# A change to a kernel

A Trainium2 kernel in raw Bass for eight cores. Each change is traced through the code before it is run; then its result is given, and at the end why.

## The inputs

From the reference program:

~~~python
kernel_name = 'mk_seq_preln_d1_jaxref_1024_ed2715'
def setup_inputs(seed: int = 0):
    np.random.seed(seed)
    _w = jnp.asarray
    def _L0_attn_setup():
        import jax, jax.numpy as jnp
        import numpy as np
        B, S, E, H = (2, 2048, 1024, 16)
        D = E // H
        key = jax.random.key(seed)
        ks = jax.random.split(key, 8)
        hidden_states = jax.random.normal(ks[0], (B, S, E), dtype=jnp.float32)
        Wq = jax.random.normal(ks[1], (E, E), dtype=jnp.float32) * 0.02
        Wk = jax.random.normal(ks[2], (E, E), dtype=jnp.float32) * 0.02
        Wv = jax.random.normal(ks[3], (E, E), dtype=jnp.float32) * 0.02
        bq = jnp.zeros((E,), jnp.float32)
        bk = jnp.zeros((E,), jnp.float32)
        bv = jnp.zeros((E,), jnp.float32)
        eye = jnp.eye(E, dtype=jnp.float32)
        Wfq = eye + jax.random.normal(ks[4], (E, E), dtype=jnp.float32) * 0.02
        Wfk = eye + jax.random.normal(ks[5], (E, E), dtype=jnp.float32) * 0.02
        bfq = jnp.zeros((E,), jnp.float32)
        bfk = jnp.zeros((E,), jnp.float32)
        return dict(hidden_states=hidden_states, Wq=Wq, bq=bq, Wk=Wk, bk=bk, Wv=Wv, bv=bv, Wfq=Wfq, bfq=bfq, Wfk=Wfk, bfk=bfk)
    _L0_attn_in = _L0_attn_setup()
    def _L0_ffn_setup():
        import jax, jax.numpy as jnp
        import numpy as np
        HIDDEN = 1024
        INNER = 4096
        def _weight_quant(w):
            scale = 1.0 / jnp.clip(jnp.mean(jnp.abs(w)), 1e-05)
            wq = jnp.clip(jnp.round(w * scale), -1.0, 1.0) / scale
            return w + jax.lax.stop_gradient(wq - w)
        def _act_quant(x):
            scale = 127.0 / jnp.clip(jnp.max(jnp.abs(x), axis=-1, keepdims=True), 1e-05)
            xq = jnp.clip(jnp.round(x * scale), -128.0, 127.0) / scale
            return x + jax.lax.stop_gradient(xq - x)
        def _bitlinear(x, w):
            return jnp.einsum('bsi,oi->bso', _act_quant(x), _weight_quant(w))
        key = jax.random.key(seed)
        k0, k1, k2, k3 = jax.random.split(key, 4)
        x = jax.random.normal(k0, (4, 2048, HIDDEN), dtype=jnp.float32)
        w_gate = jax.random.normal(k1, (INNER, HIDDEN), dtype=jnp.float32) / np.sqrt(HIDDEN)
        w_up = jax.random.normal(k2, (INNER, HIDDEN), dtype=jnp.float32) / np.sqrt(HIDDEN)
        w_down = jax.random.normal(k3, (HIDDEN, INNER), dtype=jnp.float32) / np.sqrt(INNER)
        return {'x': x, 'w_gate': w_gate, 'w_up': w_up, 'w_down': w_down}
    _L0_ffn_in = _L0_ffn_setup()
    _d = {
        "L0_attn_hidden_states": _L0_attn_in["hidden_states"],
        "L0_attn_Wq": _L0_attn_in["Wq"],
        "L0_attn_bq": _L0_attn_in["bq"],
        "L0_attn_Wk": _L0_attn_in["Wk"],
        "L0_attn_bk": _L0_attn_in["bk"],
        "L0_attn_Wv": _L0_attn_in["Wv"],
        "L0_attn_bv": _L0_attn_in["bv"],
        "L0_attn_Wfq": _L0_attn_in["Wfq"],
        "L0_attn_bfq": _L0_attn_in["bfq"],
        "L0_attn_Wfk": _L0_attn_in["Wfk"],
        "L0_attn_bfk": _L0_attn_in["bfk"],
        "L0_ffn_w_gate": _L0_ffn_in["w_gate"],
        "L0_ffn_w_up": _L0_ffn_in["w_up"],
        "L0_ffn_w_down": _L0_ffn_in["w_down"],
    }
    _x0 = _d["L0_attn_hidden_states"]
    _d["L0_attn_hidden_states"] = jax.random.normal(jax.random.fold_in(jax.random.key(seed), 1), (4, 4096, 1024), dtype=_x0.dtype)
    del _x0
    return _d
~~~

## The kernel

This version passes the check below. Parts that the changes do not touch are left out, as marked.

~~~python
import numpy as np
import ml_dtypes
import concourse.bass as bass
import concourse.mybir as mybir
from concourse.bass_utils import run_bass_kernel_spmd
from contextlib import ExitStack
F32 = mybir.dt.float32
F16 = mybir.dt.float16
BF16 = mybir.dt.bfloat16
I32 = mybir.dt.int32
F8 = mybir.dt.float8e4
AX = mybir.AxisListType.X
# ... lines 13 to 16 left out
CH = D // 128
# ... lines 18 to 21 left out
TQ = 16
# ... lines 23 to 27 left out
NE = 8
# ... lines 29 to 33 left out
NPRE = 3
LAG = 3
AD = 5
FD = 4
# ... lines 38 to 41 left out
    def wait_ge(self, name, value):
        if value <= self.met.get(name, 0):
            return
        self.met[name] = value
        if self.held:
            self.e.wait_ge(*self.held)
        self.held = (self.sems[name], value)
    def put(self, inst, done=None, by=1):
        if self.held:
            inst.wait_op(self.held[0], self.held[1], "sem-ge")
            self.held = None
        if done:
            inst.then_inc(self.sems[done], by)
        return inst
    def tick(self, inst, own):
        self.put(inst, own)
        self.n += 1
        return self.n
    def after(self, own, n):
        self.wait_ge(own, n)
SEMS = """
ids idh b8 bfk bfq bv dX0 dX1 dX2 dX3 dF4 dF5
dS0 dS1 dS2 dS3 dS4 dS5 dS6 dS7 dW0 dW1 dW2 dW3
dR013 dR014 dR015 dR113 dR114 dR115 dE0 dE1 dE2 dE3 dE4 dL0 dL1 dA dB0 dB1
dH0 dH1 dG00 dG01 dG02 dG10 dG11 dG12 dY0 dY1 dY2 dY3 dY4 dY5 dXone dYone
XT V CK BK K KV Q CQ MN ctx AT G U down
# ... lines 68 to 74 stand in the diff
                   dynamic_dma_scratch_size=1024)
    def ext(name, shape, dt=F32):
        return nc.dram_tensor(name, shape, dt, kind="ExternalInput")
    x_own, x_oth = ext("x_own", [NQ, D]), ext("x_oth", [NQ, D])
    w_in = {n: ext(n, [D, D]) for n in ("wk", "wfkT", "wvT", "wq", "wfqT")}
    bk8, bq8 = ext("bk8", [128, CH]), ext("bq8", [128, CH])
    b_in = {n: ext(n, [D]) for n in ("bfk", "bfq", "bv")}
    wg_in, wu_in = ext("wgT", [D, DI]), ext("wuT", [D, DI])
    wd_in = ext("wdT", [DI, D])
    id_b, id_h = ext("id_b", [128, 128], BF16), ext("id_h", [128, 128], F16)
    y_out = nc.dram_tensor("y", [NQ, D], F32, kind="ExternalOutput")
    s_eq = nc.dram_tensor("s_eq", [TQ * D, 128], BF16, kind="Internal")
    s_aq = nc.dram_tensor("s_aq", [TQ * D, 128], BF16, kind="Internal")
    s_hq = nc.dram_tensor("s_hq", [TQ * DI, 128], BF16, kind="Internal")
    top = [1152]
    def region(size):
# ... lines 91 to 135 left out
    vrb = [sb(f"vrb{k}", D, F32, o) for k, o in enumerate(
# ... lines 137 to 141 left out
    xTs = [sb(f"xT{k}", D, BF16, o) for k, o in enumerate(
        [rXT, rXT + 2048, rXT + 4096, rXT + 6144, rXT + 8192, rXT + 10240,
         rHQ, rHQ + 2048])]
    eqs = [sb(f"eq{k}", D, BF16, o) for k, o in enumerate(
# ... lines 146 to 186 left out
    def xh_of(i):
        return xhs[i % 2 if i < NE else 0]
    def xT_of(i):
        return xTs[i if i < NE else (i - NE) % 5]
# ... lines 191 to 194 left out
    S = {n: st.enter_context(nc.semaphore(n)) for n in SEMS}
# ... lines 196 to 209 left out
                w_in["wk"].ap()[h * 512:(h + 1) * 512,
                                b * 256:(b + 1) * 256]
                .rearrange("(j p) c -> p j c", p=128),
                lambda s: s.rearrange("p (j c) -> p j c", c=256),
                wnat3[:, 4 * h:4 * h + 4, b * 256:(b + 1) * 256])
    pieces = [rows("wvT", j, wv) for j in range(CH)]
    pieces += [rows("wfkT", j, wfT) for j in range(CH)]
    pieces += [block(b, h) for b in range(4) for h in range(2)]
    for j in range(CH):
        pieces += [rows("wq", j, wnat), rows("wfqT", j, wfT)]
    NC = len(pieces)
    NV = 24
    piece_no = {(c[0], c[1]): n for n, c in enumerate(pieces)}
    EARLY = (NV, NV + 1, NV + 2, NV + 4)
    def slot_of(n):
# ... lines 225 to 234 stand in the diff
    def unit_src(w, u):
        if w < 2:
            c, h = u // 2, u % 2
            return WI[w].ap()[c * 128:(c + 1) * 128, h * 2048:(h + 1) * 2048]
        return wd_in.ap()[u * 256:(u + 1) * 256, :].rearrange(
            "(c p) i -> p c i", p=128)
    def unit_dst(w, u):
        return (wg8, wu8, wd8)[w][:, u * 2048:(u + 1) * 2048]
    kept = list(range(16 - NRET, 16))
    rest = list(range(16 - NRET))
    units = [(1, 1, u) for u in rest + kept] + [(1, 0, u) for u in rest]
    units += [(2, 1, u) for u in kept] + [(1, 0, u) for u in kept]
    own = [(2, 1, u) for u in rest] + [(2, 0, u) for u in kept + rest]
    for u in range(NP1):
        own[4 * u + 3:4 * u + 3] = [(1, 2, u)]
    units += own
    NA = len(units)
    units += [(1, 2, u) for u in range(NP1, 16)] + [(2, 2, u) for u in range(16)]
    unit_no = {k: n for n, k in enumerate(units)}
    NU = len(units)
    cq_slot = {5 + m: m for m in range(9)}
    slot_q = {i: i - TQ for i in range(TQ, TKV - DEFER)}
    late_q = list(range(TQ - DEFER, TQ))
# ... lines 258 to 276 stand in the diff
    wslot_of, k = [], 0
    for n, (p_, w, u) in enumerate(units):
        if w < 2 and u in kept:
            wslot_of.append(None)
        else:
            if n == NA:
                k = 0
            wslot_of.append(k % (NWST if n < NA else NWF))
            k += 1
    prev_in_slot, loaded = {}, {}
    for n, s in enumerate(wslot_of):
        if s is None:
            loaded[n] = (f"dR{units[n][1]}{units[n][2]}", 16)
        else:
            same = [m for m in range(n) if wslot_of[m] == s]
# ... lines 292 to 295 left out
    scaled = {n: sum(1 for m in range(n + 1) if units[m][0] == 2)
              for n in range(NU)}
    order_of_scale = {1: 1, 0: 2, 2: 3}
    def wslot(n):
        s = wslot_of[n]
        if s is None:
            k = units[n][2] - 16 + NRET
            return keep[units[n][1]][:, k * 2048:(k + 1) * 2048]
        return wst[:, s * 2048:(s + 1) * 2048]
    def start_unit(q, n):
        p_, w, u = units[n]
        dst = wslot(n)
        if w == 2:
            dst = dst.rearrange("p (c i) -> p c i", i=D)
        if wslot_of[n] is None:
            if w == 0:
                q.wait_ge("BK", 2)
# ... lines 313 to 318 stand in the diff
    seq = [("V", i) for i in range(4, NE)] + [("CK", m) for m in range(CH)]
    seq += ["BK", ("K", 0), ("K", 1)]
    for i in range(TKV):
        if i >= NE:
            seq.append(("V", i))
        if i in slot_q:
            seq.append(("Q", slot_q[i]))
        if i in cq_slot:
            seq.append(("CQ", cq_slot[i]))
        if i == TKV - 1:
            seq.append(("Q", late_q[0]))
        elif i:
            seq.append(("K", i + 1))
    seq.append(("Q", late_q[1]))
    seq.append(("Q", late_q[2]))
    bank_of = {k: n % 2 for n, k in enumerate(seq)}
    bank_of["Q", late_q[3]], bank_of["Q", late_q[4]] = 0, 2
    def raw_done(i):
        return ("VRv", 1) if i == 2 else ("VRa", i + 1 if i < 2 else i)
# ... lines 338 to 358 left out
    def aq_done(t):
        return f"dB{t % 2}", 16 * ((t - AD) // 2 + 1)
    def eld_done(t):
        return f"dL{t % 2}", 16 * (t // 2 + 1)
    def ctx_bank(t, part):
        return KB[part] if t <= FD + 1 else (KB[0], T, KB[0])[part]
    def downs(t):
        return () if t < FD else range(FD - LAG + 1) if t == FD else (t - LAG,)
    lg1 = lg[:, D:2 * D]
    lq_at = {t: lg1 for t in range(TQ - DEFER + 1)}
    lq_at[late_q[1]] = lg[:, 0:D]
    lq_at[late_q[2]] = hmid[:, 2 * D:3 * D]
    lq_at[late_q[3]] = lg1
    lq_at[late_q[4]] = hmid[:, 3 * D:4 * D]
    def xsrc(i):
        t, src = (i, x_oth) if i < TQ else (i - TQ, x_own)
        return src.ap()[t * 128:(t + 1) * 128, :]
    def tensor(e):
# ... lines 377 to 387 stand in the diff
                                    start=(c == 0), stop=(c == CH - 1)),
                           key[0] if h == 1 and c == CH - 1 else None)
        def x_lhs(i):
            x = xT_of(i)
            return lambda c: x[:, c * 128:c * 128 + 128]
        def col_lhs(m):
            return lambda c: wnat[:, c * D + m * 128:c * D + m * 128 + 128]
        def bias_sum(k, b):
            pe.wait_ge("bsum", CH * (k + 1))
            pe.wait_ge(*free[b])
            for h in range(2):
                pe.put(e.matmul(AB[b][:, 512 * h:512 * h + 512], ones[...],
                                bacc[:, 512 * h:512 * h + 512], start=True,
                                stop=True), "BK" if h else None)
        def transposes(i, out):
# ... lines 403 to 408 left out
        def v4(i, j):
            pe.wait_ge("XTe", i + 1)
            pe.wait_ge(*cast_of("wvT", j))
            for h in range(2):
                pe.put(e.matmul(
                    ps[:, 1024 * i + 512 * h:1024 * i + 512 * h + 512],
                    xT_of(i)[:, j * 128:j * 128 + 128],
                    wv[:, j * D + 512 * h:j * D + 512 * h + 512],
                    start=(j == 0), stop=(j == CH - 1)),
                    "V" if h == 1 and j == CH - 1 else None)
        def xt(i):
            pe.wait_ge(*t_free[0])
            transposes(i, Tb)
            t_free[0] = ("XTe", i + 1)
        def kv(i):
            s = i % 2
            pe.wait_ge("VRv", 1)
            pe.wait_ge(*raw_done(3))
            pe.wait_ge("VC", i + 1)
            for pr in range(NPAIR):
                pe.put(e.matmul(
                    KB[pr // 3][:, PSTR * (pr % 3):PSTR * (pr % 3) + 129],
                    ek[:, s * D + pr * 128:s * D + pr * 128 + 128],
                    vst[:, s * 1040 + pr * PSTR:s * 1040 + pr * PSTR + 129],
                    start=(i == 0 and pr % 3 == 0),
                    stop=(i == TKV - 1 and pr in (2, 5, 7))),
                    "KV" if pr == NPAIR - 1 else None)
        def k_(i):
            pe.wait_ge("XTe", i + 1)
# ... lines 438 to 447 stand in the diff
        def mean(w):
            pe.wait_ge("msum", order_of_scale[w])
            pe.wait_ge(*t_free[0])
            pe.put(e.matmul(T[:, 0:1], ones[...], msum[:, w:w + 1], start=True,
                            stop=True), "MN")
            t_free[0] = ("mean", order_of_scale[w])
        x_in = [9.9, 12.9, 16.3, 21.1]
        w_in_at = [9.8, 11.4, 14.6, 16.2, 19.4, 21.0, 22.6, 24.2]
        order4 = [(x_in[i] - 1.4, i, -1) for i in range(4)]
        order4 += [(max(x_in[i], w_in_at[j]), i, j) for i in range(4)
                   for j in range(CH)]
# ... lines 459 to 471 stand in the diff
            for j in (2 * (m // 2), 2 * (m // 2) + 1):
                pe.wait_ge(*cast_of("wk", j))
            product(("CK", m), col_lhs(m), wfT, cke_done(m))
        bias_sum(0, bank_of["BK"])
        free[bank_of["BK"]] = ("BKe", 1)
        k_(0)
        k_(1)
        for i in range(TKV):
            if i == NE:
                kv(i - 1)
            if i >= NE:
                v_(i)
            if i in slot_q:
                q_(slot_q[i])
            if i in cq_slot:
                m = cq_slot[i]
# ... lines 488 to 493 stand in the diff
                    free[bank_of["CQ", m]] = ("CQe", m + 1)
            if i in mean_at:
                mean(mean_at[i])
            if i == TKV - 1:
                q_(late_q[0])
            elif i:
                k_(i + 1)
            if i >= NE:
                kv(i)
            elif i:
                kv(i - 1)
            if NE <= i + 2 < TKV:
                xt(i + 2)
        q_(late_q[1])
        def ctx(t, part, bank):
# ... lines 509 to 512 left out
            for k, pr in enumerate(prs):
# ... lines 514 to 519 left out
        def aq_transposes(t):
            pe.wait_ge(*t_free[0])
            pe.wait_ge("idh", 16)
            pe.wait_ge("aq16", t + 1)
            for c in range(CH):
                pe.put(e.transpose(Th[:, c * 128:(c + 1) * 128],
                                   aq16[:, c * 128:(c + 1) * 128], identh[...]),
                       "AT" if c == CH - 1 else None)
            t_free[0] = ("aqT", t + 1)
        def down(t, h):
            if t:
                pe.wait_ge("y", 2 * (t - 1) + h + 1)
            else:
                pe.wait_ge("cm", 3 * (FD + 1) + 2 + h)
# ... lines 534 to 555 left out
        aq_transposes(0)
        ctx(1, 0, KB[0])
        for t in range(TQ):
            if 0 < t <= FD:
                pe.wait_ge("cm", 3 * t + 3)
                for k in range(3):
                    ctx(t + 1, k, KB[k])
            for oc in range(8):
                b = oc % 2
                k = 8 * t + oc
                if k < 2:
                    pe.wait_ge("TQ", late_q[3] + 1)
                else:
                    pe.wait_ge("silu", k - 1)
                if t < AD:
                    pe.wait_ge("aqT", t + 1)
                else:
# ... lines 573 to 584 stand in the diff
                        pe.wait_ge("TQ", late_q[4] + 1)
                        ctx(t + 1, 1, KB[1])
                        ctx(t + 1, 2, KB[2])
                    else:
                        pe.wait_ge("cm", 3 * t + 3)
                        ctx(t + 1, 0, KB[0])
                        pe.wait_ge(*t_free[0])
                        ctx(t + 1, 1, T)
                        t_free[0] = ("cm", 3 * (t + 1) + 2)
# ... lines 594 to 601 stand in the diff
        for t in range(TQ - LAG, TQ):
            down(t, 0)
            down(t, 1)
    def sync(e):
        sp = Queue(e, S)
        def load(sem, out, in_):
            sp.put(e.dma_start(out, in_), sem, 16)
        def load_x(i):
            if i >= 4:
                sp.wait_ge("XH", i - 3)
            load(x_done(i)[0], xr[:, (i % 4) * D:(i % 4 + 1) * D], xsrc(i))
        def load_bias(n, dst):
            load(n, dst[...], b_in[n].ap().rearrange("(a d) -> a d", a=1)
                 .broadcast_to([128, D]))
        def load_piece(n):
            if n >= 8:
                sp.wait_ge(*cast_at[n - 8])
            load(f"dS{n % 8}", pieces[n][3](slot_of(n)), pieces[n][2])
# ... lines 620 to 630 left out
        for i in range(4, NE):
# ... lines 632 to 635 left out
        for n in range(8, NV):
# ... lines 637 to 640 left out
        for n in range(NV, NV + 8):
            load_piece(n)
        def load_xf(t):
# ... lines 644 to 647 left out
            elif k < 4:
                sp.wait_ge("XH", TKV - 3 + k)
            elif k < NXF:
# ... lines 651 to 654 left out
        for i in range(TKV):
            if i < 2:
                for n in range(NV + 8 + 4 * i, NV + 12 + 4 * i):
# ... lines 658 to 660 left out
            if i == NE:
# ... lines 662 to 666 left out
            elif i >= TKV - 4:
# ... lines 668 to 671 left out
        def load_eld(t):
            if t >= 2:
                sp.wait_ge("ctx", 3 * (t - 2) + 3)
            elif t == 1:
# ... lines 676 to 684 left out
        def aq_move(t):
            sp.wait_ge("aqb", t - AD + 1)
# ... lines 687 to 692 left out
            sp.wait_ge("dA", 16 * (t - AD + 1))
# ... lines 694 to 707 left out
        def hq_back(t):
            for h in range(2):
                if t >= 3:
                    sp.wait_ge("down", 2 * (t - 3) + 2)
                if t == 2 and h == 0:
                    sp.wait_ge(*y_done(1))
                sp.wait_ge("Q", TQ)
                sp.wait_ge("EQ", TQ - 1)
                for k in range(NEQ):
                    sp.wait_ge(*eqs_done(TQ - 1 - k))
                sp.wait_ge(f"dH{h}", 16 * (t + 1))
                b, o = hqT_at(t, 16 * h)
                sp.put(e.dma_start(b[:, o:o + 2048], hq_rows(t, h),
                                   transpose=True), f"dG{h}{t % 3}", 16)
        load_eld(0)
        for n in range(NA, NA + NWF):
            start_unit(sp, n)
        load_eld(1)
        load_xf(4)
        load_xf(5)
        for t in range(TQ):
            if t + 2 < TQ:
                load_eld(t + 2)
            if t == 0:
# ... lines 732 to 742 stand in the diff
                load_xf(NXF)
            if NXF < t + 2 < TQ:
                load_xf(t + 2)
            if t == FD + 1:
                hq_back(2)
            if t > FD:
                hq_back(t - 2)
            if AD <= t + 1 < TQ:
                aq_move(t + 1)
        hq_back(TQ - 2)
        hq_out(TQ - 1)
        hq_back(TQ - 1)
        for t in range(TQ - 1 - LAG, TQ):
            store_y(t)
        for t in range(TQ - NXF, TQ):
            sp.wait_ge(*y_done(t))
        sp.put(e.nop())
    def vector(e):
        v = Queue(e, S)
        def cast(n):
            name, j, _, view, out = pieces[n]
            v.wait_ge(f"dS{n % 8}", 16 * (n // 8 + 1))
            if n >= NV:
                v.wait_ge("BK", 1)
            v.put(e.tensor_copy(out, view(slot_of(n))), "castv")
        def stats(i):
            s = i % 4
            v.wait_ge(*x_done(i))
            for h in range(2):
                k = v.tick(e.bn_stats(
                    bnst[:, s * 12 + 6 * h:s * 12 + 6 * h + 6],
                    xr[:, s * D + 512 * h:s * D + 512 * h + 512]), "dve")
            v.after("dve", k)
            v.put(e.bn_aggr(mv[:, 2 * s:2 * s + 2],
                            bnst[:, s * 12:s * 12 + 12]), "mv")
        def x_hat(i):
            s = i % 4
            v.wait_ge("r", i + 1)
            if i >= NE:
                v.wait_ge("XT", i)
            elif i >= 2:
                v.wait_ge("XT", i - 1)
            v.put(e.tensor_scalar(
                xh_of(i)[...], xr[:, s * D:(s + 1) * D], mv[:, 2 * s:2 * s + 1],
                rr[:, s:s + 1], op0=ALU.subtract, op1=ALU.mult), "XH")
        def xt_out(i):
            v.wait_ge("XT", i + 1)
            v.put(e.tensor_copy(xT_of(i)[...], bank4(i) if i < 4 else Tb), "XTe")
# ... lines 791 to 800 left out
        def tq(t):
# ... lines 802 to 805 left out
            elif t == late_q[1]:
                v.wait_ge("EK", TKV)
            elif t == late_q[3]:
# ... lines 809 to 821 left out
        def cqe(m):
# ... lines 823 to 827 left out
            else:
                v.wait_ge("BK", 2)
                v.wait_ge("bfq", 16)
                v.put(e.tensor_tensor(bqc[...], bqc[...], b, op=ALU.add), "CQe")
        def mean1(w):
            v.wait_ge("unit", unit_no[1, w, 15] + 1)
            v.put(e.reduce_sum(msum[:, w:w + 1], absc[:, 16 * w:16 * w + 16],
                               axis=AX), "msum")
# ... lines 836 to 846 left out
        def bias_row(k, j):
            v.wait_ge("b8", 32)
            v.wait_ge(*cast_of(("wfkT", "wfqT")[k], j))
# ... lines 850 to 852 left out
                inst = e.scalar_tensor_tensor(bacc[...], w, b, bacc[...],
                                              op0=ALU.mult, op1=ALU.add)
            else:
                if k:
                    v.wait_ge("BK", 1)
                inst = e.tensor_scalar(bacc[...], w, b, None, op0=ALU.mult)
            v.put(inst, "bsum")
        def rz_(i):
            v.wait_ge("EK", i + 1)
            v.put(e.reciprocal(rz[:, i % 2:i % 2 + 1], zk[:, i % 2:i % 2 + 1]),
                  "rz")
        v.put(e.memset(ones[...], 1.0), "memset")
        v.put(e.memset(cst[:, 0:1], EPS), "memset")
        v.put(e.memset(cst[:, 1:2], -ROUND32), "memset")
        v.put(e.memset(kvs[...], 0.0), "memset")
# ... lines 868 to 893 stand in the diff
            cast(n)
        cke(0)
        bias_row(0, 0)
        bias_row(0, 1)
        cast(20)
        cke(2)
        bias_row(0, 2)
        bias_row(0, 3)
        cast(22)
        cke(4)
        bias_row(0, 4)
        bias_row(0, 5)
        cke(6)
        bias_row(0, 6)
        bias_row(0, 7)
        v.wait_ge("bfk", 16)
        v.wait_ge("BK", 1)
# ... lines 911 to 917 stand in the diff
        tk(1)
        cast(NV + 4)
        for i in range(TKV):
            if i:
                rz_(i)
            if NE <= i + 2 < TKV:
# ... lines 924 to 930 stand in the diff
            if i in mean_at:
                mean1(mean_at[i])
                mean2(mean_at[i])
            if i in slot_q:
                tq(slot_q[i])
                mq(slot_q[i])
            if i in cq_slot:
                cqe(cq_slot[i])
            if 0 < i < TKV - 1:
                tk(i + 1)
            if NE <= i + 2 < TKV:
                xt_out(i + 2)
            if i - 5 in range(CH):
                bias_row(1, i - 5)
        tq(late_q[0])
# ... lines 946 to 957 left out
        def ctx(t, part, bank):
# ... lines 959 to 974 left out
            v.wait_ge("xb", t + 1)
# ... lines 976 to 1014 left out
        def ln2c(t):
            s = 8 * (t % 2)
            v.wait_ge("xc", t + 1)
            k = v.tick(e.tensor_reduce(l2[:, s + 1:s + 2], tmp[...], axis=AX,
                                       op=ALU.max, apply_absolute_value=True),
                       "dve")
            v.after("dve", k)
            if t:
                v.wait_ge("r2", t)
            else:
                v.wait_ge("r2a", 1)
            v.put(e.tensor_scalar(
                l2[:, s + 2:s + 3], l2[:, s + 1:s + 2], l2[:, s:s + 1], EPS,
                op0=ALU.mult, op1=ALU.max), "mxr")
            v.wait_ge("mxr", t + 1)
            k = v.tick(e.reciprocal(l2[:, s + 3:s + 4], l2[:, s + 2:s + 3]),
                       "dve")
            v.after("dve", k)
            v.put(e.tensor_scalar(
                l2[:, s + 4:s + 5], l2[:, s + 3:s + 4], l2[:, s:s + 1], 127.0,
                op0=ALU.mult, op1=ALU.mult), "f2")
            v.wait_ge("deq", 2)
            for k in range(2):
                v.put(e.tensor_scalar(
                    l2[:, s + 5 + k:s + 6 + k], l2[:, s + 2:s + 3],
                    msum[:, 8 + k:9 + k], None, op0=ALU.mult), "sgu")
        def aqt(t):
            s = t % 2
            v.wait_ge("AT", t + 1)
            v.put(e.tensor_scalar(aqT[:, s * D:(s + 1) * D], Th, -ROUND16, None,
                                  op0=ALU.add), "aqT")
        def aq_row(t):
            v.wait_ge("aq16", t + 1)
            v.put(e.tensor_scalar(aq16[...].bitcast(BF16), aq16[...], -ROUND16,
                                  None, op0=ALU.add), "aqb")
# ... lines 1050 to 1057 stand in the diff
        mq(late_q[2])
        tq(late_q[4])
        mq(late_q[3])
        mq(late_q[4])
        def y_(t, h):
            x2 = xf(t, 512 * h, 512 * h + 512)
            d = 8 * (t % 8)
            if h == 0:
                v.wait_ge("hc", t + 1)
                v.wait_ge("deq", 3)
                k = v.tick(e.tensor_scalar(
                    hsc[:, d + 3:d + 4], hsc[:, d + 1:d + 2], msum[:, 10:11],
                    None, op0=ALU.mult), "dve")
                v.after("dve", k)
            v.wait_ge("down", 2 * t + h + 1)
            v.put(e.scalar_tensor_tensor(
                x2, KB[1 + h], hsc[:, d + 3:d + 4], x2, op0=ALU.mult,
                op1=ALU.add), "y")
        def h_(t, oc):
# ... lines 1077 to 1083 left out
            elif k > 1:
# ... lines 1085 to 1091 left out
                v.put(e.tensor_reduce(
                    hmx[:, s2 + k:s2 + k + 1], hmid[:, D * k:D * k + D],
                    axis=AX, op=ALU.max, apply_absolute_value=True), "hmx")
        def h_scale(t):
            s, s2 = 8 * (t % 8), 4 * (t % 2)
            v.wait_ge("hmx", 4 * t + 4)
            k = v.tick(e.tensor_reduce(hsc[:, s:s + 1], hmx[:, s2:s2 + 4],
                                       axis=AX, op=ALU.max), "dve")
            v.after("dve", k)
            v.put(e.tensor_scalar(hsc[:, s + 1:s + 2], hsc[:, s:s + 1], EPS,
                                  1.0 / 127.0, op0=ALU.max, op1=ALU.mult), "hc")
            v.wait_ge("hc", t + 1)
            v.put(e.reciprocal(hsc[:, s + 2:s + 3], hsc[:, s + 1:s + 2]), "hs")
        for t in range(TQ):
            if 0 < t <= FD:
                for k in range(3):
# ... lines 1108 to 1116 stand in the diff
                        ctx(t + 1, 0, ctx_bank(t + 1, 0))
# ... lines 1118 to 1135 stand in the diff
        for t in range(TQ - LAG, TQ):
            y_(t, 0)
            y_(t, 1)
    def scalar(e):
        a = Queue(e, S)
        last_junk = [0]
        def rstd(i):
            s = i % 4
            a.wait_ge("memset", 4)
            a.wait_ge("mv", i + 1)
            k = a.tick(e.activation(lnv[:, s:s + 1], mv[:, 2 * s + 1:2 * s + 2],
                                    ACTF.Ln, bias=cst[:, 0:1], scale=1.0), "act")
            a.after("act", k)
            a.put(e.activation(rr[:, s:s + 1], lnv[:, s:s + 1], ACTF.Exp,
                               bias=0.0, scale=-0.5), "r")
        def cast(n):
            name, j, _, view, out = pieces[n]
            a.wait_ge(f"dS{n % 8}", 16 * (n // 8 + 1))
            if n >= NV:
                a.wait_ge("BK", 1)
            a.put(e.activation(out, view(slot_of(n)), ACTF.Copy, bias=0.0,
                               scale=1.0), "casta")
# ... lines 1158 to 1164 stand in the diff
            a.wait_ge("CK", m + 1)
            a.put(e.activation(wck[:, m * D:(m + 1) * D], AB[bank_of["CK", m]],
                               ACTF.Copy, bias=0.0, scale=1.0), "CKa")
        def unit(n):
            p_, w, u = units[n]
            b = wslot(n)
            if p_ == 1:
                k = 16 * w + u
                a.wait_ge(*loaded[n])
                if wslot_of[n] is None and last_junk[0]:
                    a.wait_ge("unit", last_junk[0])
                a.put(e.activation(
                    junk[...] if wslot_of[n] is None else b, b, ACTF.Abs,
                    bias=0.0, scale=1.0, accum_out=absc[:, k:k + 1],
                    saturate=False), "unit")
                if wslot_of[n] is None:
                    last_junk[0] = n + 1
                return
            a.wait_ge("usc", scaled[n])
            if w == 0 and u == 16 - NRET:
                a.wait_ge("BK", 2)
# ... lines 1186 to 1198 stand in the diff
        cast(3)
        rstd(3)
# ... lines 1201 to 1215 stand in the diff
        cast(19)
        cke(1)
        cast(21)
        cke(3)
        cast(23)
        unit(0)
        cke(5)
        unit(1)
        cke(7)
        unit(2)
        def ek_(i):
            a.wait_ge("MK", i + 1)
            if i >= 2:
                a.wait_ge("KV", i - 1)
            a.put(e.activation(
# ... lines 1231 to 1233 left out
        def ve(i):
            s = i % 2
            b = vraw(i) if i < NE else AB[bank_of["V", i]]
            o = vst[:, s * 1040:(s + 1) * 1040].rearrange(
                "p (c k) -> p c k", k=PSTR)
            if i < NE:
                a.wait_ge(*raw_done(i))
            else:
                a.wait_ge("V", i + 1)
# ... lines 1243 to 1248 left out
            a.put(e.activation(
# ... lines 1250 to 1252 left out
                scale=1.0), "VC")
        def eq_(t):
# ... lines 1255 to 1257 left out
            else:
                a.wait_ge("BK", 2)
            a.wait_ge("MQ", t + 1)
            a.put(e.activation(
                eq_buf(t)[...], lq_at[t], ACTF.Exp,
                bias=nm[:, 2 + t % 6:3 + t % 6], scale=1.0), "EQ")
            if t <= TQ - DEFER:
                a.wait_ge("EQ", t + 1)
                store_eq(a, t)
        def tail_unit(k):
            unit(NA + k)
            start_unit(a, NA + k + NWF)
        ek_(0)
        ve(0)
        ek_(1)
        for i in range(TKV):
            us = slot_units[i]
# ... lines 1275 to 1286 stand in the diff
            if NE <= i + 3 < TKV:
                rstd(i + 3)
            if i in slot_q:
                eq_(slot_q[i])
            for n in us[1:2]:
                unit(n)
            if 0 < i < TKV - 1:
                ek_(i + 1)
            for n in us[2:]:
                unit(n)
        tail_unit(0)
        a.wait_ge("KV", TKV)
        a.wait_ge("memset", 4)
        for b in (1, 2):
            npr = 3 if b < 2 else 2
# ... lines 1302 to 1322 left out
        def aq(t):
            s = 8 * (t % 2)
            a.wait_ge("f2", t + 1)
            if t > AD:
                a.wait_ge("dA", 16 * (t - AD))
            elif t:
# ... lines 1329 to 1335 left out
        def silu_(t, oc):
# ... lines 1337 to 1340 left out
            elif n == 2:
# ... lines 1342 to 1348 left out
        def hq_(t, g):
            if t:
                a.wait_ge(f"dH{g // 2}", 16 * t)
            else:
                a.wait_ge("EQ", TQ - 1)
            a.wait_ge("hr", 4 * t + g + 1)
            a.put(e.activation(
                hqs[:, g * D:(g + 1) * D], hmid[:, g * D:(g + 1) * D],
                ACTF.Copy, bias=-ROUND32, scale=1.0), "hq")
        for t in range(TQ):
            us = ffn_units.get(t, {})
            for oc in range(8):
                if 0 < t <= FD and oc < 2:
                    hq_(t - 1, 2 * oc)
                    silu_(t, oc)
# ... lines 1364 to 1370 stand in the diff
                    if us[oc] + NWF < NU:
                        start_unit(a, us[oc] + NWF)
            if t >= FD:
                for g in range(4):
                    hq_(t, g)
    def gpsimd(e):
        g = Queue(e, S)
        def unit(n):
            p_, w, u = units[n]
            if p_ == 1:
                return
            b = wslot(n)
            if wslot_of[n] is None:
                g.wait_ge("unit", unit_no[1, w, u] + 1)
            else:
                g.wait_ge(*loaded[n])
            g.wait_ge("scale", order_of_scale[w])
            g.put(e.tensor_scalar(b, b, msum[:, 4 + w:5 + w], ROUND32,
                                  op0=ALU.mult, op1=ALU.add), "usc")
        def x_bias(t):
            g.wait_ge("bv", 16)
            g.wait_ge(*x2in_done(t))
            g.put(e.tensor_tensor(xf(t), xf(t), bvb[...], op=ALU.add), "xb")
        def h_round(t, k):
            o = hmid[:, k * D:(k + 1) * D]
            s = 8 * (t % 8) + 2
# ... lines 1397 to 1402 stand in the diff
        x_bias(0)
        x_bias(1)
        for t in range(TQ):
            if t:
                for k in range(4):
                    h_round(t - 1, k)
            if t + 2 < TQ:
                x_bias(t + 2)
            for n in ffn_units.get(t, {}).values():
                unit(n)
        for k in range(4):
            h_round(TQ - 1, k)
    with nc.Block() as blk:
        blk.tensor(tensor)
        blk.vector(vector)
# ... lines 1418 to 1422 left out
def _layouts(inputs):
# ... lines 1424 to 1426 left out
    B, S, _ = hs.shape
    half = S // 2
    base = {
# ... lines 1430 to 1433 left out
        "wfqT": np.ascontiguousarray(f32("L0_attn_Wfq").T),
# ... lines 1435 to 1446 left out
    for c in range(2 * B):
# ... lines 1448 to 1451 left out
        maps.append(m)
    return maps
def kernel(**inputs):
    nc = build_nc()
    res = run_bass_kernel_spmd(nc, _layouts(inputs), core_ids=list(range(8)))
    B, S, E = inputs["L0_attn_hidden_states"].shape
# ... lines 1458 to 1463 left out
~~~

## The check

Each version is built for the chip and then run in the instruction-level simulator with its race detector on. The run must end, and the outputs must be finite and agree with the reference within bounds. A version can fail by a data race, a semaphore race, a deadlock, NaN or inf, wrong values, a read of memory that it has not written, or a refusal by the build. The simulator fills memory that was never written with NaN and refuses most reads of bytes that still belong to an earlier tile. The race detector takes semaphore waits and drains, with what follows from them, as order. Queue order serves between TensorE's matmuls and transposes, except in the row-tile case below; on another engine it does not order a compute instruction's write after an earlier compute instruction's read, whatever the distance. It also counts as data races, when nothing orders them, two engines on one PSUM bank and 32-partition quadrant, reads included; two matmuls from different row tiles of one tiling mode into one bank and quadrant; and two Pool instructions in which different Q7 cores both read or both write the same 16 partitions, the cores being counted from each operand's start partition. A wait on an engine's compute instruction covers its earlier compute instructions. Most reads of SBUF or PSUM bytes last written under another tensor's name are refused, padding included.

## Change 1, to the kernel above

~~~diff
--- before.py
+++ after.py
@@ -68,7 +68,7 @@
 dve memset mv XH XTe VRv CKv castv TK MK TQ MQ rz CQe BKe msum mean scale
 deq kvsv rden cm x2 mv2 xc r2 mxr f2 sgu aqT h hmx hs hc y
 aqb bsum act r r2a VRa CKa casta EK VE VC EQ unit kvsa aq16 silu hq
-xb usc hr
+xb usc hr castp
 """.split()
 def build_nc():
     nc = bass.Bass("TRN2", target_bir_lowering=False,
@@ -225,10 +225,14 @@
         return stage[:, (n % 8) * D:(n % 8 + 1) * D]
     def on_dve(n):
         return n >= 8 and (n % 2 == 0 if n < NV else n % 4 != 3)
+    def cast_by(n):
+        if n >= NV and n % 4 == 1:
+            return "castp"
+        return "castv" if on_dve(n) else "casta"
     cast_at = {}
     for n in range(NC):
-        k = "castv" if on_dve(n) else "casta"
-        cast_at[n] = (k, 1 + sum(1 for m in range(n) if on_dve(m) == on_dve(n)))
+        k = cast_by(n)
+        cast_at[n] = (k, 1 + sum(1 for m in range(n) if cast_by(m) == k))
     def cast_of(name, j):
         return cast_at[piece_no[name, j]]
     WI = [wg_in, wu_in, wd_in]
@@ -258,19 +262,20 @@
     slot_len = [4 + (4 if i >= NE else 0) +
                 (4 if i in cq_slot or TQ <= i < TKV - DEFER else 0)
                 for i in range(TKV - 2)]
+    slot_share = [0 if i < 4 else l / 2 if i < NE else l
+                  for i, l in enumerate(slot_len)]
     slot_units = {i: [] for i in range(TKV)}
     for n in range(NPRE, NA):
-        want = sum(slot_len[:4]) + (n + 1 - NPRE) * sum(slot_len[4:]) / (
-            NA - NPRE)
+        want = (n + 1 - NPRE) * sum(slot_share) / (NA - NPRE)
         slot_units[next(i for i in range(TKV - 2) if sum(
-            slot_len[:i + 1]) >= want - 1e-6)].append(n)
+            slot_share[:i + 1]) >= want - 1e-6)].append(n)
     slot_of_unit = {n: i for i, l in slot_units.items() for n in l}
     mean_at = {slot_of_unit[unit_no[1, w, 15]] + 2: w for w in range(2)}
     ffn_units = {}
     n1 = NA
     n1 += NTAIL
-    for t, at_oc in enumerate([(1, 2, 3, 5, 6, 7), (2, 3, 4, 5, 6, 7),
-                               (3, 4, 5, 6, 7), (2, 3, 4, 5, 6, 7), (2, 3, 4, 5, 6)]):
+    for t, at_oc in enumerate([(1, 2, 3, 4, 5, 6, 7), (2, 3, 4, 5, 6), (2, 3, 4, 5, 6, 7),
+                               (2, 3, 4, 5, 6, 7), (2, 3, 4, 5)]):
         ffn_units[t] = {oc: n1 + k for k, oc in enumerate(at_oc)}
         n1 += len(at_oc)
     assert n1 == NU
@@ -313,6 +318,7 @@
             else:
                 q.wait_ge(*cast_at[NC - 1])
                 q.wait_ge(*cast_at[NC - 2])
+                q.wait_ge(*cast_at[NC - 3])
         elif prev_in_slot[n] is not None:
             q.wait_ge("unit", prev_in_slot[n] + 1)
         q.put(q.e.dma_start(dst, unit_src(w, u)), loaded[n][0], 16)
@@ -377,11 +383,13 @@
         pe = Queue(e, S)
         free = [raw_done(0), raw_done(1), ("cm", 3)]
         t_free = [raw_done(2)]
-        def product(key, lhs, rhs, freed):
+        def product(key, lhs, rhs, freed, row=None):
             b = bank_of[key]
             pe.wait_ge(*free[b])
             free[b] = freed
             for h in range(2):
+                if h == 1 and row:
+                    xt(row)
                 for c in range(CH):
                     pe.put(e.matmul(AB[b][:, 512 * h:512 * h + 512], lhs(c),
                                     rhs[:, c * D + 512 * h:c * D + 512 * h + 512],
@@ -438,10 +446,10 @@
             pe.wait_ge(*cke_done(7))
             pe.wait_ge(*cke_done(6))
             product(("K", i), x_lhs(i), wck, ("TK", i + 1))
-        def v_(i):
+        def v_(i, row=None):
             pe.wait_ge("XTe", i + 1)
             product(("V", i), x_lhs(i), wv,
-                    raw_done(i) if i < NE else ("VC", i + 1))
+                    raw_done(i) if i < NE else ("VC", i + 1), row)
         def q_(t):
             pe.wait_ge("CQe", 8)
             product(("Q", t), x_lhs(TQ + t), wcq, ("TQ", t + 1))
@@ -459,13 +467,17 @@
         for _, i, j in sorted(order4):
             if j < 0:
                 transposes(i, bank4(i))
-            else:
+            elif j < 6:
                 v4(i, j)
+        for i in (2, 0, 1, 3):
+            v4(i, 6)
+        v4(2, 7)
+        v4(0, 7)
+        v4(1, 7)
         xt(4)
+        v4(3, 7)
         for i in range(4, NE):
-            if i + 1 < NE:
-                xt(i + 1)
-            v_(i)
+            v_(i, i + 1 if i + 1 < NE else None)
         for m in range(CH):
             for j in (7, 6):
                 pe.wait_ge(*cast_of("wfkT", j))
@@ -488,6 +500,7 @@
                 if m < 8:
                     pe.wait_ge(*cast_of("wq", 7))
                     pe.wait_ge(*cast_of("wfqT", 7))
+                    pe.wait_ge(*cast_of("wfqT", 6))
                     product(("CQ", m), col_lhs(m), wfT, ("CQe", m + 1))
                 else:
                     bias_sum(1, bank_of["CQ", m])
@@ -573,12 +586,14 @@
                     pe.wait_ge(*aq_done(t))
                 pe.wait_ge("unit", last_w + 1)
                 half(t, oc, G[b], wg8, "G")
+                if t + 1 < AD and oc == 7:
+                    aq_transposes(t + 1)
                 if k < 2:
                     pe.wait_ge("TQ", late_q[2] + 1)
                 else:
                     pe.wait_ge("h", k - 1)
                 half(t, oc, U[b], wu8, "U")
-                if t == 2 and oc == 2:
+                if t == 2 and oc == 0:
                     mean(2)
                 if oc == 0 and (t == 0 or FD < t < TQ - 1):
                     if t == 0:
@@ -594,8 +609,6 @@
                 if FD < t < TQ - 1 and oc == 1:
                     pe.wait_ge("cm", 3 * (t + 1) + 1)
                     ctx(t + 1, 2, KB[0])
-                if t + 1 < AD and oc == 6:
-                    aq_transposes(t + 1)
             for d in downs(t):
                 down(d, 0)
                 down(d, 1)
@@ -732,11 +745,12 @@
                 for k in late_q[1:]:
                     sp.wait_ge("EQ", k + 1)
                     store_eq(sp, k)
-            else:
+            if t == FD:
+                hq_back(1)
+            if t:
                 hq_out(t - 1)
-            if t == FD:
+            if t == FD - 1:
                 hq_back(0)
-                hq_back(1)
             for d in downs(t - 1):
                 store_y(d)
             if t == 2:
@@ -868,26 +882,23 @@
         stats(0)
         x_hat(0)
         stats(1)
+        xt_out(0)
         x_hat(1)
-        xt_out(0)
+        xt_out(1)
         stats(2)
-        xt_out(1)
         x_hat(2)
         xt_out(2)
         stats(3)
         x_hat(3)
         xt_out(3)
         stats(4)
-        stats(5)
         x_hat(4)
-        x_hat(5)
-        v.wait_ge("V", 3)
+        v.wait_ge("V", 1)
         v.put(e.tensor_copy(vraw(2), ps[:, 2048:3072]), "VRv")
         xt_out(4)
         for i in range(5, NE):
-            if i + 1 < NE:
-                stats(i + 1)
-                x_hat(i + 1)
+            stats(i)
+            x_hat(i)
             xt_out(i)
             cast(2 * i - 2)
         for n in (14, 16, 18):
@@ -911,7 +922,6 @@
         v.put(e.tensor_tensor(bkc[...], bkc[...], AB[bank_of["BK"]],
                               op=ALU.add), "BKe")
         cast(NV)
-        cast(NV + 1)
         tk(0)
         cast(NV + 2)
         rz_(0)
@@ -924,7 +934,7 @@
                 x_hat(i + 2)
             if i < 4:
                 for n in range(NV + 4 * i, NV + 4 * i + 4):
-                    if n not in EARLY and on_dve(n):
+                    if n not in EARLY and cast_by(n) == "castv":
                         cast(n)
             if NE <= i + 3 < TKV:
                 stats(i + 3)
@@ -1050,8 +1060,8 @@
         for p in range(3):
             ctx(0, p, KB[p])
         ln2a(0)
+        ln2c(0)
         tq(late_q[2])
-        ln2c(0)
         tq(late_q[3])
         mq(late_q[1])
         aqt(0)
@@ -1108,9 +1118,7 @@
                     ctx(t + 1, k, ctx_bank(t + 1, k))
             for oc in range(8):
                 h_(t, oc)
-                if t == 2 and oc == 1:
-                    mean1(2)
-                if t == 2 and oc == 2:
+                if t == 2 and oc == 0:
                     mean2(2)
                 if t + 1 < TQ:
                     if oc == 0 and not 0 < t <= FD:
@@ -1118,18 +1126,19 @@
                         ctx(t + 1, 1, ctx_bank(t + 1, 1))
                     if oc == 1 and not 0 < t <= FD:
                         ctx(t + 1, 2, ctx_bank(t + 1, 2))
-                    d = 1 if 0 < t <= FD else 0
-                    if oc == 2 - d:
+                    if oc == 2:
                         ln2a(t + 1)
-                    if oc == 3 - d:
+                    if oc == 3:
                         ln2b(t + 1)
-                    if oc == 4 - d:
+                    if oc == 4:
                         ln2c(t + 1)
                     if oc == 6 and t + 1 < AD:
                         aqt(t + 1)
                     elif oc == 6:
                         aq_row(t + 1)
             h_scale(t)
+            if t == 1:
+                mean1(2)
             for d in downs(t):
                 y_(d, 0)
                 y_(d, 1)
@@ -1158,7 +1167,7 @@
         def v_raw(i):
             b = (ps[:, 1024 * i:1024 * i + 1024] if i < 4 else
                  AB[bank_of["V", i]])
-            a.wait_ge("V", i + 1)
+            a.wait_ge("V", i + 2 if i < 2 else i + 1)
             a.put(e.activation(vraw(i), b, ACTF.Copy, bias=0.0, scale=1.0),
                   "VRa")
         def cke(m):
@@ -1186,13 +1195,14 @@
             if w == 1 and u == 16 - NRET:
                 a.wait_ge(*cast_at[NC - 1])
                 a.wait_ge(*cast_at[NC - 2])
+                a.wait_ge(*cast_at[NC - 3])
             if w == 2 and u == 0:
                 a.wait_ge("Q", TQ)
             a.put(e.activation(unit_dst(w, u), b, ACTF.Sign, bias=cst[:, 1:2],
                                scale=1.0, saturate=False), "unit")
         rstd(0)
+        rstd(1)
         cast(0)
-        rstd(1)
         cast(1)
         rstd(2)
         cast(2)
@@ -1201,15 +1211,13 @@
         for n in range(4, 8):
             cast(n)
         rstd(4)
-        rstd(5)
         v_raw(0)
         v_raw(1)
         v_raw(3)
         for i in range(5, NE):
-            if i + 1 < NE:
-                rstd(i + 1)
+            rstd(i)
+            v_raw(i - 1)
             cast(2 * i - 1)
-            v_raw(i - 1)
         cast(15)
         cast(17)
         v_raw(NE - 1)
@@ -1275,12 +1283,12 @@
             if i:
                 ve(i)
             for w in (1, 0):
-                if i == (14, 4)[w]:
+                if i == (14, 7)[w]:
                     for u in kept:
                         start_unit(a, unit_no[1, w, u])
             if i < 4:
                 for n in range(NV + 4 * i, NV + 4 * i + 4):
-                    if n not in EARLY and not on_dve(n):
+                    if cast_by(n) == "casta":
                         cast(n)
             for n in us[0:1]:
                 unit(n)
@@ -1364,7 +1372,7 @@
                     hq_(t - 1, 2 * oc + 1)
                 else:
                     silu_(t, oc)
-                if t + 1 < TQ and oc == (4 if 0 < t <= FD else 5):
+                if t + 1 < TQ and oc == 5:
                     aq(t + 1)
                 if oc in us:
                     unit(us[oc])
@@ -1397,6 +1405,14 @@
             g.wait_ge("hs", t + 1)
             g.put(e.tensor_scalar(o, o, hsc[:, s:s + 1], ROUND32, op0=ALU.mult,
                                   op1=ALU.add), "hr")
+        def cast(n):
+            name, j, _, view, out = pieces[n]
+            g.wait_ge(f"dS{n % 8}", 16 * (n // 8 + 1))
+            g.wait_ge("BK", 1)
+            g.put(e.tensor_copy(out, view(slot_of(n))), "castp")
+        for n in range(NV, NC):
+            if cast_by(n) == "castp":
+                cast(n)
         for i in range(TKV):
             for n in slot_units[i]:
                 unit(n)
~~~

### Trace

1. Hunks in order.
   - SEMS gains `castp`. `cast_by` gives n>=24 with n%4==1 to Pool, and `cast_at` is recounted.
   - `slot_share` redistributes the weight units and so shifts `mean_at`. The `ffn_units` lists change.
   - `start_unit` and the ACT `unit` add `cast_at[NC - 3]`.
   - `product`/`v_` take `row`, so `xt(row)` sits between halves (bank T).
   - The v4 tail is reordered (order of `V`), and CQ waits on wfqT 6.
   - `aq_transposes` moves to oc 7 and `mean(2)` to oc 0.
   - SP issues `hq_back(0)` and `hq_back(1)` earlier.
   - The DVE prologue is reordered, `VRv` waits V 1, and cast 25 leaves DVE.
   - `ln2c(0)` precedes `tq(late_q[2])`. `mean1`/`mean2` of w=2 and the ln2 slots move.
   - ACT: `v_raw` thresholds, rstd order, kept loads for w=1 at slot 7, `aq` at oc 5. Pool gains casts.

2. Cast counts. Pieces are 8+8+8+16, so NC=40; wq j is 24+2j and wfqT j is 25+2j.
   - castp: 25, 29, 33, 37 (wfqT 0, 2, 4, 6), and Pool's loop issues them ascending.
   - castv: 8..22 even, then 24, 26, 28, then 30 (i=1), 32, 34, 36, 38.
   - casta: 0..7, odd 9..23, 27, 31, 35, 39.
   Every engine issues in count order, so each count names its own piece.

3. Are Pool's writes safe? `out` is wfT, read by the CK products and by `bias_row(0, ·)` on DVE. Pool waits `"BK", 1`; `bias_sum(0)` follows CK on PE and itself waits bsum 8, so both readers are finished. The stage slot is read after `dS`: piece 25 waits dS1 >= 64. Its refill, `load_piece(33)`, waits `cast_at[25]` = castp 1. The operands are SBUF tiles with no PSUM operand, legal for Pool.

4. Readers of the Pool casts. `bias_row(1, j)` waits `cast_of("wfqT", j)`, so j=2 gets castp 2. CQ waits wq 7 (castv 38), wfqT 7 (casta 39, covering 27, 31, 35) and the new wfqT 6 (castp 4, covering all four). For reuse of the stage, NC-1, NC-2 and NC-3 are exactly the last casta, castv and castp, and both places got the third wait. Other reuses of the stage, if any, are in left-out lines.

5. Unit slots. TKV=32, NRET=3 from the dR names. Shares: slot 4 has 2, 5 to 7 have 4 each, 8 to 13 have 12, 14 and 15 have 8, 16 to 26 have 12, 27 to 29 have 8: total 258. NA-3 is about 61 to 65 units, near 4.1 each. Unit 15 needs about 53, slot 11 (cumulative 62), so mean 1 is at 13. Its first pass-2 user is unit 29, near 114, slot 17. Unit 34 falls in slot 18, so mean 0 is at 20. The first (2,0) unit, near index 48 to 52, falls in about slot 24. ACT therefore never meets a scale ahead of its mean. The kept unit 13 falls in slot 10 and its load is now issued at 7, with all casts done by slot 3. No cycle.

6. FFN unit count: old 6+6+5+6+5=28, new 7+5+6+6+4=28, so the assert still holds. NP1+NTAIL=4 follows from it; up to (1,2,15) there are 16-NP1 units = NTAIL+12, and 7+5=12. So the last abs unit runs at t=1, oc 6. `mean1(2)` at the end of DVE's t=1 waits for it, and `h_scale(1)` is already issued, so Pool and ACT are not starved. PE's `mean(2)` at t=2, oc 0 waits msum 3; DVE's `mean2(2)` follows h_(2,0), which needs the U half issued before the mean. ACT's first (2,2,0) unit is at oc 2. The chain runs forward. The sixteen (2,2) units end at t=4, oc 5, before the first down.

7. V order. Does a count still name its row? Entries with j>=6 are dropped by `elif j < 6` and written out. Completion: row 2 gives V=1, row 0 V=2, row 1 V=3, row 3 V=4. DVE reads ps[2048:3072], row 2, at V 1. `v_raw(0)` waits 2, `v_raw(1)` 3, `v_raw(3)` 4. Each row still takes j in order 0..7 with start only at j=0.

8. Could `xt(4)` ahead of v4(3,7) deadlock? It waits VRv 1, which needs V 1 and `x_hat(4)`. The latter needs rstd(4), after casts 4..7 and before `v_raw(0)` on ACT. All are available. T is freed by row 2's copy, and v4(3,7) uses row 3's banks.

9. `v_(4, 5)`: halves in AB[0] after VRa 1, and in between `xt(5)` needs x_hat(5), thus rstd(5). ACT gives that after v_raw(3), whose V 4 is earlier on PE. Then v_raw(4) waits V 5, after the second half. For i=6: rstd(6) follows v_raw(4), and xt(6) sits inside v_(5). For i=7 likewise; v_(6) needs VRa 4. VRa runs 0, 1, 3, 4, 5, 6, 7, agreeing with `raw_done`. The first half is stopped before T is written, and T is not part of AB[0] or AB[1].

10. Early prologue. rstd(1) now precedes cast(0) and needs stats(1), which DVE issues before `xt_out(0)`: no cycle. xt_out(1) needs T1, behind v4(0,0) and v4(0,1), needing casts 0 and 1, both before rstd(2). T3 lies behind j=4 products, needing cast 4 after rstd(3), and stats(3) only needs T2.
    Reuse of mv, bnst and rr by stats(4): x(4)'s load waited XH 1, so x_hat(0) is over.

11. `aq_transposes(t+1)` at oc 7. DVE blocks at oc 6 in `aqt` for AT. PE must get there: G at k=8t+7 needs silu 8t+6 (row oc 5), and aq16 comes from ACT at oc 5, fed by ln2c at DVE oc 4. The transposes come before the U wait `h` >= 8t+6, which h_(t,5) already met. No cycle. T is ordered through `t_free`: aqT 3 before mean(2), mean 3 before aq_transposes(3).

12. `ln2c(0)` earlier: it waits r2a 1 from ACT, in left-out lines. ACT's late eq waits are on MQ, and `mq(late_q[1])` came after ln2c(0) in the old order as well; so r2a could not hang on it. `tq(late_q[2])` yields TQ, which PE waits on later by name. f2 no longer covers that tq for `aq(0)`; the placement of aq16 is left out.

13. SP. `hq_back(0)` at t=3 follows hq_out(2) and waits dH 16; `hq_back(1)` at t=4 waits dH 32 with hq_out(1) issued at t=2. Increments of dH cannot mix: ACT's `hq_` waits `dH` >= 16t before refilling hqs. Destinations 0 and 1 are guarded by Q, EQ and eqs_done; formerly hq_out(3) ordered them later too. The address map `hqT_at` is left out, so what shares those bytes cannot be checked beyond the named waits. The transposes stay on SP's stream.

14. Weighing. Nothing printed leaves a dependency open. The riskiest new access is Pool's write into wfT, closed by `g.wait_ge("BK", 1)` and, for its readers, `pe.wait_ge(*cast_of("wfqT", 6))`. Remaining risk lies in unseen overlays: the earlier hq_back destinations, aq16, and stage reuse. If a fault exists, a data race there is likeliest; the forecast is a pass.

Verdict before the run: it passes the check (chance of passing: 80 in 100).

### Result

The version passed the check.

## Why change 1 passed

A near version failed with a data race:

~~~text
RaceCondition: Single-core race (core 0)
READ(wfT_66) without proper synchronization with prior op WRITE(wfT_66) which is Pool instruction #7, but this READ is only synchronized with Pool instructions through #6.
Prior Instruction I-7805 :  PL TensorCopy wait:S[dS1]>=80 out=[dt.bfloat16@wfT_66_set+4096:[[8192, 128], [1, 1024]]] in=[dt.float32@stage_68_set+1024:[[8192, 128], [1, 1024]]]  update:S[castp]++1
[cut]
~~~

From that version to this one:

~~~diff
--- before.py
+++ after.py
@@ -501,4 +501,5 @@
                     pe.wait_ge(*cast_of("wq", 7))
                     pe.wait_ge(*cast_of("wfqT", 7))
+                    pe.wait_ge(*cast_of("wfqT", 6))
                     product(("CQ", m), col_lhs(m), wfT, ("CQe", m + 1))
                 else:
~~~

The change moves wfqT pieces 25, 29, 33 and 37 from DVE to Pool, so the CQ products read a `wfT` cast by Pool and ACT, beside a `wnat` whose wq pieces DVE casts. `cast_of("wfqT", 7)` is piece 39, on `casta`, and `cast_of("wq", 7)` is piece 38, on `castv`; neither counts Pool. The added `pe.wait_ge(*cast_of("wfqT", 6))` is castp 4, the last Pool cast, and by the check's rule a wait on a compute instruction covers that engine's earlier compute instructions.

The near version lacks this line. Its message names a Pool TensorCopy with `wait:S[dS1]>=80` and `wfT_66_set+4096`. That fits piece 33: 16 × (33 // 8 + 1) = 80, 4 × 1024 = 4096, stage slot 33 % 8 = 1. It is wfqT 4, castp 3.

The reader is likely a CQ matmul, the instruction the differing line precedes. "Through #6" likely comes from the loads: `load_piece(37)` waits `cast_at[29]`, castp 2, and piece 39 is loaded after it, so casta 39 carries pieces 25 and 29 but not 33 or 37.

The rule is the checker's need for an order between engines; the message puts it as "without proper synchronization with prior op". The Trainium skill's overview page likewise says engines synchronise only through semaphores.

The trace in hindsight. The forecast was right. Step 4 decided it: "castp 4, covering all four" names the wait whose removal gives the message; step 14 repeats it as the riskiest access. 

Recounted: 40 pieces, castp on 25, 29, 33 and 37; shares 258; 7+5+6+6+4 = 28; `silu` and `h` at 8t+6.

Step 12 rested on left-out r2a and aq16 lines, step 13 on the unprinted `hqT_at`, and step 4 on unseen stage reuse. The pass settles these for the checker: no race or deadlock there. It settles nothing about the chip, which was not run.

To carry over. When some producers of one buffer move to another engine with its own semaphore, list every reader and check that it waits, directly or through a chain, on a count of each producing engine that covers the pieces it reads, since waits on the former engines' counts need no longer cover the moved writes.
